# A change to a kernel

A Trainium2 kernel in Tile. Each change is traced through the code before it is run; then its result is given, and at the end why.

## The inputs

From the reference program:

~~~python
kernel_name = 'mk_adj_preln_d2_adj_512_f85b59'
def setup_inputs(seed: int = 0):
    np.random.seed(seed)
    _w = jnp.asarray
    def _rec_inputs():
        import jax
        import jax.numpy as jnp
        _gk = jax.random.key(seed)
        x = -0.0003929 + 0.9999 * jax.random.normal(jax.random.fold_in(_gk, 1), (128, 128, 512), jnp.float32)
        _w = (1.0 + jnp.arange(128, dtype=jnp.float32)) ** -0.5
        _w = _w / _w.mean()
        _pij = jnp.clip(0.0625 * _w[:, None] * _w[None, :], 0.0, 1.0)
        _a = jax.random.uniform(jax.random.fold_in(_gk, 2), (128, 128)) < _pij
        _a = jnp.logical_or(_a, jnp.swapaxes(_a, -1, -2))
        _a = jnp.logical_or(_a, jnp.eye(128, dtype=bool))
        _af = _a.astype(jnp.float32)
        _af = _af * jax.random.uniform(jax.random.fold_in(_gk, 3), (128, 128), jnp.float32, 0.05, 1)
        adj = _af
        return x, adj
    x, adj = _rec_inputs()
    def _L0_gnn_setup():
        import jax, jax.numpy as jnp
        import numpy as np
        B, N, F_IN, F_OUT = (16, 2048, 512, 512)
        key = jax.random.key(seed)
        k1, k2, k3 = jax.random.split(key, 3)
        x = jax.random.normal(k1, (B, N, F_IN), dtype=jnp.float32)
        adj = jax.random.uniform(k2, (N, N), dtype=jnp.float32)
        bound = np.sqrt(6.0 / F_OUT)
        weight = jax.random.uniform(k3, (F_IN, F_OUT), dtype=jnp.float32, minval=-bound, maxval=bound)
        bias = jnp.zeros((F_OUT,), dtype=jnp.float32)
        return {'x': x, 'adj': adj, 'weight': weight, 'bias': bias}
    _L0_gnn_all = _L0_gnn_setup()
    _L0_gnn_in = {k: v for k, v in _L0_gnn_all.items() if k in ('weight', 'bias', )}
    del _L0_gnn_all
    def _L1_gnn_setup():
        import jax, jax.numpy as jnp
        import numpy as np
        B, N, D, H = (4, 2048, 512, 8)
        HD = D // H
        key = jax.random.key(seed)
        ks = jax.random.split(key, 10)
        x = jax.random.normal(ks[0], (B, N, D), dtype=jnp.float32)
        adj = (jax.random.uniform(ks[1], (N, N)) < 0.1).astype(jnp.float32)
        s = 1.0 / np.sqrt(D)
        Wq = jax.random.normal(ks[2], (D, D), dtype=jnp.float32) * s
        Wk = jax.random.normal(ks[3], (D, D), dtype=jnp.float32) * s
        Wv = jax.random.normal(ks[4], (D, D), dtype=jnp.float32) * s
        Wo = jax.random.normal(ks[5], (D, D), dtype=jnp.float32) * s
        bq = jnp.zeros((D,), jnp.float32)
        bk = jnp.zeros((D,), jnp.float32)
        bv = jnp.zeros((D,), jnp.float32)
        bo = jnp.zeros((D,), jnp.float32)
        return {'x': x, 'adj': adj, 'Wq': Wq, 'bq': bq, 'Wk': Wk, 'bk': bk, 'Wv': Wv, 'bv': bv, 'Wo': Wo, 'bo': bo}
    _L1_gnn_all = _L1_gnn_setup()
    _L1_gnn_in = {k: v for k, v in _L1_gnn_all.items() if k in ('Wq', 'bq', 'Wk', 'bk', 'Wv', 'bv', 'Wo', 'bo', )}
    del _L1_gnn_all
    return {
        "x": x,
        "adj": adj,
        "L0_gnn_weight": _L0_gnn_in["weight"],
        "L0_gnn_bias": _L0_gnn_in["bias"],
        "L1_gnn_Wq": _L1_gnn_in["Wq"],
        "L1_gnn_bq": _L1_gnn_in["bq"],
        "L1_gnn_Wk": _L1_gnn_in["Wk"],
        "L1_gnn_bk": _L1_gnn_in["bk"],
        "L1_gnn_Wv": _L1_gnn_in["Wv"],
        "L1_gnn_bv": _L1_gnn_in["bv"],
        "L1_gnn_Wo": _L1_gnn_in["Wo"],
        "L1_gnn_bo": _L1_gnn_in["bo"],
    }
~~~

## The kernel

This version passes the check below.

~~~python
from contextlib import ExitStack
import concourse.bass as bass
import concourse.tile as tile
from concourse import mybir
from concourse.masks import make_identity
from concourse._compat import with_exitstack
F32 = mybir.dt.float32
U16 = mybir.dt.uint16
BF16 = mybir.dt.bfloat16
AF = mybir.ActivationFunctionType
ALU = mybir.AluOpType
AX = mybir.AxisListType
EPS = 1e-5
NEG = 1e9
A11, A12, S1, A22, S2, S3, S4 = range(7)
W11, T1, W21, T2, W22, T3, T4 = range(7)
P1, P5, P2, P6, P3, P7, P4 = PRODUCTS = (
    (A11, W11),
    (S1, T1),
    (A12, W21),
    (S2, T2),
    (S4, W22),
    (S3, T3),
    (A22, T4),
)
LEFT_AT = {A11: 0, A12: 4, S1: 8, A22: 12, S2: 16, S3: 20, S4: 24}
LEFT_MORE = {A12: 28, A22: 31, S1: 34, S4: 37}
RIGHT_AT = {W11: 0, T1: 4, W21: 11, T2: 18, W22: 22, T3: 29, T4: 33}
SLOTS = 40
PARTS = ((0, 8), (8, 16), (16, 24), (24, 32), (32, 40))
def slot_of(left, k, n):
    if not left:
        return RIGHT_AT[k] + n
    return LEFT_AT[k] + n if n < 4 else LEFT_MORE[k] + n - 4
WINOGRAD_LEFT = ((4, 0, 1, True), (1, 1, 3, False), (5, 1, 0, True), (6, 2, 5, True))
WINOGRAD_RIGHT = ((4, 3, 1, True), (1, 1, 0, True), (5, 3, 1, True), (6, 2, 5, True))
PHASES = {
    False: (((2, 2, 0), (0, 0, 1), (1, 1, 2), (3, 6, 3)), ((6, 3, 2), (5, 5, 1)), ((4, 4, 1),)),
    True: (((2, 2, 0), (0, 0, 1), (3, 6, 2), (1, 1, 3)), ((6, 3, 3), (5, 5, 1)), ((4, 4, 1),)),
}
FIRST_LEFT = ((4, 0, 3, False), (5, 2, 3, True), (6, 1, 0, True), (2, 0, 2, False), (1, 1, 3, False))
FIRST_RIGHT = ((4, 0, 3, False), (5, 1, 3, True), (6, 2, 0, True), (1, 0, 1, False), (2, 2, 3, False))
SEVEN = ((3, 6, 0, 0), (0, 5, 0, 1), (2, 3, 0, 2), (1, 0, 0, 3), (4, 4, 1, 0), (5, 2, 1, 1), (6, 1, 1, 2))
def combine_one(engine, t, left, pair, step):
    def twice(n):
        x, y = (slot_of(left, k, n) for k in pair)
        return t[:, x : y + 1 : y - x, :]
    out, x, y, minus = step
    engine.tensor_tensor(twice(out), twice(x), twice(y), ALU.subtract if minus else ALU.add)
@with_exitstack
def kernel_body(
    ctx: ExitStack,
    tc: tile.TileContext,
    x: bass.AP,
    adj: bass.AP,
    w0: bass.AP,
    b0: bass.AP,
    wq: bass.AP,
    bq: bass.AP,
    wk: bass.AP,
    bk: bass.AP,
    wv: bass.AP,
    bv: bass.AP,
    wo: bass.AP,
    bo: bass.AP,
    out: bass.AP,
):
    nc = tc.nc
    B, N, D = x.shape
    P = 128
    H = 8
    HD = D // H
    NC = D // P
    GB = 4
    NG = B // GB
    SCALE = HD ** -0.5
    const = ctx.enter_context(tc.tile_pool(name="const", bufs=1))
    wp = ctx.enter_context(tc.tile_pool(name="wp", bufs=1))
    dp = ctx.enter_context(tc.tile_pool(name="dp", bufs=1, space=bass.MemoryType.DRAM))
    xp = ctx.enter_context(tc.tile_pool(name="xp", bufs=8))
    hp = ctx.enter_context(tc.tile_pool(name="hp", bufs=2))
    op = ctx.enter_context(tc.tile_pool(name="op", bufs=1))
    qp = ctx.enter_context(tc.tile_pool(name="qp", bufs=1))
    ap = ctx.enter_context(tc.tile_pool(name="ap", bufs=1))
    sp = ctx.enter_context(tc.tile_pool(name="sp", bufs=6))
    ps_c = ctx.enter_context(tc.tile_pool(name="ps_c", bufs=1, space=bass.MemoryType.PSUM))
    ps_t = ctx.enter_context(tc.tile_pool(name="ps_t", bufs=2, space=bass.MemoryType.PSUM))
    def halves(out, lhsT, rhs, **flags):
        for y in range(0, P, P // 2):
            nc.tensor.matmul(out[y : y + P // 2], lhsT[:, y : y + P // 2], rhs, **flags)
    def small_bank(name):
        return ps_t.tile([P, 512], F32, tag="bank", name=name)
    bank = {k: ps_c.tile([P, 512], F32, tag=f"bank_{k}", name=f"bank_{k}") for k in ("a0", "a1", "d0", "d1", "b", "c")}
    turn = [0]
    att_buf = [ap.tile([P, H, P], F32, tag=f"att{b}", name=f"att{b}") for b in range(GB + 1)]
    planes_dram = [dp.tile([P, 2, H * P], U16, tag=f"planes_{b}", name=f"planes_{b}") for b in range(GB)]
    h_dram = [dp.tile([P, 2, H * P], U16, tag=f"planes_h_{y}", name=f"planes_h_{y}") for y in range(2)]
    adj_sb, an = (att_buf[2][:, i, :] for i in range(2))
    bias_part = att_buf[4][:, 0:NC, :].rearrange("p c f -> p (c f)")
    ones = att_buf[4][:, NC, :]
    xts, staged = {}, {}
    def source(g, half):
        return staged.get((g, half)) if (g, half) in staged else xts[g, half]
    def load_x(g, halves=(0, 1), stage=False):
        for half in halves:
            if stage:
                slots = op_att.t[:, (LEFT_AT[A11], LEFT_AT[S2])[half] :][:, :8, :]
                t = staged[g, half] = slots.rearrange("p (j c) f -> p j (c f)", j=2)
            else:
                t = xts[g, half] = xp.tile([P, 2, D], F32, tag="xt", name=f"xt_{g}_{half}")
            b = g * GB + 2 * half
            nc.sync.dma_start(t, x[b : b + 2].rearrange("b n f -> n b f"))
    w_sb, w_dram = {}, {}
    w_buf = [wp.tile([P, SLOTS, P], F32, tag=f"w{i}", name=f"w{i}") for i in range(3)]
    class Weight:
        def __init__(self, t):
            self.t = t
        def blocks(self, k):
            return self.t[:, RIGHT_AT[k] : RIGHT_AT[k] + 4, :].rearrange("p (c r) f -> p c (r f)", c=2)
        def slot(self, k, n):
            return self.t[:, slot_of(False, k, n), :]
    def blocks_in_dram(w):
        return w.rearrange("(k c p) (o f) -> k o p c f", p=P, c=2, f=256)
    def load_w(name, w, t, parts=slice(0, 4)):
        w_sb[name] = Weight(t)
        for k, row, column in ((W11, 0, 0), (W21, 1, 0), (T1, 0, 1), (W22, 1, 1))[parts]:
            nc.sync.dma_start(w_sb[name].blocks(k), blocks_in_dram(w)[row, column])
    def keep_w(name):
        w_dram[name] = dp.tile([P, SLOTS, P], F32, tag=f"w_{name}", name=f"wd_{name}")
        nc.sync.dma_start(w_dram[name], w_sb[name].t)
    def load_b(name, b):
        t = const.tile([P, D], F32, name=f"b_{name}")
        nc.sync.dma_start(t, b.partition_broadcast(P))
        return t
    xts[0, 0] = xp.tile([P, 2, D], F32, tag="xt", name="xt_0_0")
    nc.sync.dma_start(adj_sb, adj)
    nc.sync.dma_start(xts[0, 0][:, 0, :], x[0])
    nc.sync.dma_start(xts[0, 0][:, 1, :], x[1])
    load_w("0", w0, w_buf[0], slice(0, 2))
    load_x(0, (1,))
    load_w("0", w0, w_buf[0], slice(2, 4))
    b0_bc = load_b("0", b0)
    load_x(1)
    load_w("q", wq, w_buf[1])
    bqk = const.tile([P, 2, NC], F32, name="bqk")
    with nc.allow_non_contiguous_dma(reason="two bias vectors, once"):
        nc.sync.dma_start(bqk[:, 0, :], bq.rearrange("(c p) -> p c", p=P))
        nc.sync.dma_start(bqk[:, 1, :], bk.rearrange("(c p) -> p c", p=P))
    load_w("k", wk, w_buf[2])
    bo_bc = load_b("o", bo)
    bv_c = const.tile([P, NC], F32, name="bv_c")
    with nc.allow_non_contiguous_dma(reason="one bias vector, once"):
        nc.sync.dma_start(bv_c, bv.rearrange("(c p) -> p c", p=P))
    load_x(2)
    ident = const.tile([P, P], F32, name="ident")
    ident16 = const.tile([P, P], BF16, name="ident16")
    mhalf = const.tile([P, 2], F32, name="mhalf")
    ant = const.tile([P, N], F32, name="ant")
    msk = const.tile([P, N], F32, name="msk")
    warm = const.tile([P, 1], F32, name="warm")
    def constants():
        nc.vector.memset(mhalf, -0.5)
        nc.vector.memset(ones, 1.0)
        nc.scalar.activation(warm, mhalf[:, 0:1], AF.Exp)
        make_identity(nc, ident)
        nc.gpsimd.tensor_copy(ident16, ident)
        deg = const.tile([P, 1], F32, name="deg")
        nc.vector.tensor_reduce(deg, adj_sb, AX.X, ALU.add)
        degc = const.tile([P, 1], F32, name="degc")
        nc.vector.tensor_scalar(degc, deg, 1.1754944e-38, None, ALU.max)
        dis = const.tile([P, 1], F32, name="dis")
        nc.gpsimd.tensor_tensor(dis, degc, mhalf[:, 0:1], ALU.pow)
        pos = const.tile([P, 1], F32, name="pos")
        nc.vector.tensor_scalar(pos, deg, 0.0, None, ALU.is_gt)
        disz = const.tile([P, 1], F32, name="disz")
        nc.vector.tensor_tensor(disz, dis, pos, ALU.mult)
        nc.vector.tensor_scalar(an, adj_sb, disz, None, ALU.mult)
        spin(7)
        pt_an = small_bank("pt_an")
        nc.tensor.transpose(pt_an[:, :N], an, ident)
        ln1(0, 0, (0,))
        nc.vector.tensor_scalar(ant, pt_an[:, :N], disz, None, ALU.mult)
        ln1(0, 0, (1,))
        nc.vector.tensor_scalar(msk, adj_sb, 1.0, NEG, ALU.subtract, ALU.mult)
        gcn_norm(0, 0)
        gcn_norm(0, 1)
    def combine_w(name, engine, steps=(0, 1, 2, 3)):
        t = w_sb[name].blocks
        for k in steps:
            out, x, y, f = (
                (T3, W22, T1, ALU.subtract),
                (T2, T3, W11, ALU.add),
                (T4, W21, T2, ALU.subtract),
                (T1, T1, W11, ALU.subtract),
            )[k]
            engine.tensor_tensor(t(out), t(x), t(y), f)
    INNER = [((T1, W22), step) for step in FIRST_RIGHT[:3]]
    INNER += [((W21, T4), WINOGRAD_RIGHT[0])]
    INNER += [((T1, W22), step) for step in FIRST_RIGHT[3:]]
    INNER += [((W21, T4), step) for step in WINOGRAD_RIGHT[1:]]
    def combine_inner(name, engine, steps=range(9)):
        for k in steps:
            pair, step = INNER[k]
            combine_one(engine, w_sb[name].t, False, pair, step)
    wo_rows = []
    def load_wo():
        for y in range(2):
            t = xp.tile([P, 2, D], F32, tag="xt", name=f"wo_{y}")
            nc.sync.dma_start(t, wo[y * 256 : (y + 1) * 256].rearrange("(c p) f -> p c f", p=P))
            wo_rows.extend((t[:, 0], t[:, 1]))
    def output_bias_part(c):
        part = bias_part
        if c == 0:
            nc.vector.tensor_scalar(part, wo_rows[0], bv_c[:, 0:1], None, ALU.mult)
        else:
            nc.vector.scalar_tensor_tensor(part, wo_rows[c], bv_c[:, c : c + 1], part, ALU.mult, ALU.add)
    def output_bias():
        pb = small_bank("pb")
        nc.tensor.matmul(pb, ones, bias_part, start=True, stop=True)
        nc.vector.tensor_tensor(bo_bc, pb, bo_bc, ALU.add)
    third = att_buf[3][:, 0:NC].rearrange("p c f -> p (c f)")
    class Norm:
        def __init__(self, src, name):
            self.src = src
            self.st = sp.tile([P, 2, 6], F32, tag="st", name=f"st_{name}")
            self.mv = sp.tile([P, 2, 2], F32, tag="mv", name=f"mv_{name}")
            self.ve = sp.tile([P, 2], F32, tag="ve", name=f"ve_{name}")
            self.rs = sp.tile([P, 2], F32, tag="rs", name=f"rs_{name}")
            self.nb = sp.tile([P, 2], F32, tag="nb", name=f"nb_{name}")
        def statistics(self, j):
            nc.vector.bn_stats(self.st[:, j, :], self.src[:, j, :])
            nc.vector.bn_aggr(self.mv[:, j, :], self.st[:, j, :])
        def scale(self, js):
            c = slice(js[0], js[-1] + 1)
            nc.gpsimd.tensor_scalar(self.ve[:, c], self.mv[:, c, 1], EPS, None, ALU.add)
            nc.gpsimd.tensor_tensor(self.rs[:, c], self.ve[:, c], mhalf[:, c], ALU.pow)
            for j in js:
                nc.gpsimd.tensor_scalar(
                    self.nb[:, j : j + 1], self.mv[:, j, 0:1], self.rs[:, j : j + 1], -1.0, ALU.mult, ALU.mult
                )
    def normalised(src, j, norm, name, start=False):
        rs, nb = norm.rs, norm.nb
        if start:
            h = third
        else:
            h = hp.tile([P, D], F32, tag="h", name=name)
        nc.scalar.activation(h, src[:, j, :], AF.Relu, bias=nb[:, j : j + 1], scale=rs[:, j : j + 1])
        return h
    def add_bias(t, bias, src=None, engine=nc.gpsimd):
        src = t if src is None else src
        engine.tensor_tensor(t, src, bias.unsqueeze(1).to_broadcast([P, t.shape[1], D]), ALU.add)
    class Operands:
        def __init__(self, name):
            self.t = op.tile([P, SLOTS, P], F32, tag=name, name=name)
        def blocks(self, i):
            return self.t[:, LEFT_AT[i] : LEFT_AT[i] + 4, :].rearrange("p (c j) n -> p c j n", c=2)
        def slot(self, i, n):
            return self.t[:, slot_of(True, i, n), :]
        def blocks_of(self, b):
            half, j = divmod(b, 2)
            first = LEFT_AT[S1 if half else A11]
            return self.t[:, first + j : first + 8 : 2, :]
        def combine(self, engine, inner=True, then=None, within=None):
            t, then, within = self.blocks, then or engine, within or engine
            engine.tensor_tensor(t(S3), t(A11), t(S1), ALU.subtract)
            engine.tensor_tensor(t(S1), t(S1), t(A22), ALU.add)
            then.tensor_tensor(t(S2), t(S1), t(A11), ALU.subtract)
            then.tensor_tensor(t(S4), t(A12), t(S2), ALU.subtract)
            if inner:
                for step in FIRST_LEFT:
                    combine_one(within, self.t, True, (S1, S4), step)
                for step in WINOGRAD_LEFT:
                    combine_one(within, self.t, True, (A12, A22), step)
    op_mix, op_norm, op_att = (Operands(f"op_{k}") for k in "aho")
    tail = []
    class Projection:
        def __init__(self, a, w, region, weights_stay, first=None, inner=True, whole=None):
            self.a, self.w, self.region, self.stay, self.first = a, w, region, weights_stay, first
            self.inner, self.whole = inner, whole if inner else None
        def matmul(self, out, left, right, start):
            lhsT, rhs = (right, left) if self.stay else (left, right)
            halves(out, lhsT, rhs, start=start, stop=True, skip_group_check=True)
        def product(self, out, product, fresh):
            i, k = product
            out = out.rearrange("p (r f) -> p r f", r=2)
            left, right = self.left.blocks(i), self.right.blocks(k)
            for c in range(2):
                for r in range(2):
                    start = fresh and c == 0 and r == 0
                    if self.stay:
                        self.matmul(out[:, r], left[:, c], right[:, c, r * P : (r + 1) * P], start)
                    else:
                        self.matmul(out[:, r], left[:, c, r, :], right[:, c, :], start)
        def seven(self, product, fresh, banks):
            i, k = product
            for x, y, b, place in (s for c in banks for s in SEVEN if s[2] == c):
                self.matmul(
                    bank[f"d{b}"][:, place * P : (place + 1) * P],
                    self.left.slot(i, x),
                    self.right.slot(k, y),
                    fresh and place == 0,
                )
        def phase(self, out, product, n):
            i, k = product
            for m, (x, y, place) in enumerate(PHASES[self.stay][n]):
                self.matmul(
                    out[:, place * P : (place + 1) * P],
                    self.left.slot(i, x),
                    self.right.slot(k, y),
                    n == 0 and m == 0,
                )
        def cut(self, half, y):
            t = self.region(half, y)
            return t.rearrange("p r (j f) -> p j r f" if self.stay else "p j (r f) -> p j r f", f=P)
        def add(self, dst, src, f=ALU.add):
            nc.vector.tensor_tensor(dst, dst, src, f)
        @staticmethod
        def two(d0, d1):
            return bass.AP(d0.tensor, d0.offset, [d0.ap[0], [d1.offset - d0.offset, 2], d0.ap[-1]])
        def diagonal(self, dst):
            return self.two(dst[:, 0, 0, :], dst[:, 1, 1, :])
        def across(self, dst):
            return self.two(*((dst[:, 1, 0, :], dst[:, 0, 1, :])[:: 1 if self.stay else -1]))
        def read(self, half, y, src):
            t = self.region(half, y)
            nc.vector.tensor_tensor(t, src.rearrange("p (r f) -> p r f", r=2), t, ALU.add)
        def read_first(self, half, y, src):
            if self.first is None:
                self.read(half, y, src)
            else:
                self.first(self.region(half, y), src.rearrange("p (r f) -> p r f", r=2), y)
        def seven_parts(self, half, y):
            dst = self.cut(half, y)
            diagonal = self.diagonal(dst)
            m = [bank[f"d{b}"].rearrange("p (s f) -> p s f", f=P) for b in range(2)]
            columns = m[0][:, 0:2].unsqueeze(2).to_broadcast([P, 2, 2, P])
            return dst, diagonal, m, columns
        def read_columns(self, half, y, first=False):
            dst, _, _, columns = self.seven_parts(half, y)
            if first and self.first is not None:
                self.first(dst.rearrange("p j r f -> p r j f"), columns, y)
            else:
                self.add(dst.rearrange("p j r f -> p r j f"), columns)
        def read_three(self, half, y, n):
            _, diagonal, m, _ = self.seven_parts(half, y)
            if n == 0:
                self.add(diagonal, m[1][:, 0:1].to_broadcast([P, 2, P]))
            else:
                self.add(diagonal, m[1][:, 1:3])
        def read_across(self, half, y, column):
            dst, _, m, _ = self.seven_parts(half, y)
            if not self.stay:
                if column == 0:
                    self.add(self.across(dst), m[0][:, 2:4])
            elif column == 0:
                self.add(dst[:, 1, 0], m[0][:, 3])
            else:
                self.add(dst[:, 0, 1], m[0][:, 2])
        def read_minus(self, half, y):
            _, diagonal, m, _ = self.seven_parts(half, y)
            self.add(diagonal, m[0][:, 2:4], ALU.subtract)
        def read_phase(self, half, y, src, n, part=(0, 1)):
            dst, m = self.cut(half, y), src.rearrange("p (s f) -> p s f", f=P)
            if n == 0:
                self.add(self.diagonal(dst), m[:, 1:4:2] if self.stay else m[:, 1:3])
            elif n == 1:
                if 0 in part:
                    self.add(self.across(dst), m[:, 2:4])
                if 1 in part:
                    self.add(dst[:, 0], m[:, 0:2])
            else:
                self.add(dst[:, 1], m[:, 1:2].to_broadcast([P, 2, P]))
        def read_others(self):
            self.read_across(0, 1, 0)
            self.read_minus(0, 1)
            self.read_across(0, 1, 1)
        def step(self, n):
            a, inner = bank[f"a{turn[0]}"], self.inner
            t, m = self.region(1, 0), bank["c"]
            left = tail.pop(0) if n in (1, 2) and tail else None
            if n == 0:
                self.left, self.right = self.a(), w_sb[self.w]
                self.product(a, P1, True)
                self.read_first(0, 0, a)
            elif n == 1:
                if inner:
                    self.seven(P5, True, (0,))
                else:
                    self.product(bank["d0"], P5, True)
                if left:
                    left[0]()
                if inner:
                    self.seven(P5, True, (1,))
            elif n == 2:
                if inner:
                    self.phase(bank["b"], P2, 0)
                else:
                    self.product(bank["b"], P2, True)
                if left:
                    left[0]()
            elif n == 3:
                self.product(a, P6, False)
                self.read_first(0, 1, a)
            elif n == 4:
                if inner:
                    self.phase(bank["b"], P2, 1)
                    if self.whole:
                        self.phase(m, P4, 0)
                    self.seven(P3, False, (1, 0))
                    self.read_phase(0, 0, bank["b"], 1, (0,))
                    if self.whole:
                        self.whole(t[:, 0, :], m[:, P : 3 * P], 0)
                        self.whole(t[:, 1, P:], m[:, 3 * P :], 1)
                        self.add(t[:, 0, :P], m[:, :P])
                else:
                    self.product(bank["d0"], P3, False)
            elif n == 5 and self.whole:
                self.phase(m, P4, 1)
                self.product(a, P7, False)
                self.whole(t[:, 1, :P], m[:, 3 * P :], 1)
                self.add(t[:, 1, :P], m[:, P : 2 * P])
                self.read_others()
                self.add(t[:, 0, :], a[:, : 2 * P])
                self.add(t[:, 1, P:], a[:, 3 * P :])
                turn[0] = 1 - turn[0]
            elif n == 5:
                self.product(a, P7, False)
                reads = [lambda: self.read_first(1, 0, a), lambda: self.read(1, 1, a)]
                for f in reads if self.stay else reads[::-1]:
                    f()
                turn[0] = 1 - turn[0]
            elif self.whole:
                self.phase(bank["b"], P2, 2)
                self.phase(m, P4, 2)
                self.read_phase(0, 0, bank["b"], 2)
                a = bank[f"a{1 - turn[0]}"]
                self.add(t[:, 1, :P], a[:, 2 * P : 3 * P])
                self.read(1, 1, a)
                self.read_phase(1, 0, m, 2)
            elif inner:
                self.phase(bank["b"], P2, 2)
                self.phase(bank["c"], P4, 0)
                self.read_phase(0, 0, bank["b"], 2)
                self.read_phase(1, 0, bank["c"], 0)
                for k in (1, 2):
                    tail.append(
                        (
                            lambda k=k: self.phase(bank["c"], P4, k),
                            lambda k=k: self.read_phase(1, 0, bank["c"], k),
                        )
                    )
            else:
                self.product(bank["c"], P4, True)
                self.read(1, 0, bank["c"])
            if n == 2:
                if inner:
                    self.read_phase(0, 0, bank["b"], 0)
                else:
                    self.read(0, 0, bank["b"])
            if left:
                left[1]()
        def rest(self, n):
            inner = self.inner
            if n == 1:
                if inner:
                    self.read_columns(1, 1, True)
                else:
                    self.read_first(1, 1, bank["d0"])
            elif n == 2 and inner:
                self.read_three(1, 1, 0)
                self.read_across(1, 1, 0)
                self.read_three(1, 1, 1)
                self.read_across(1, 1, 1)
                self.read_minus(1, 1)
            elif n == 4:
                if inner:
                    self.read_three(0, 1, 0)
                    self.read_phase(0, 0, bank["b"], 1, (1,))
                    self.read_three(0, 1, 1)
                    self.read_columns(0, 1)
                    if not self.whole:
                        self.read_others()
                else:
                    self.read(0, 1, bank["d0"])
        def steps(self):
            steps = [[lambda n=n: self.step(n), lambda n=n: self.rest(n)] for n in range(7)]
            return steps
    scale1, op_a, op_h, op_o = {}, {}, {}, {}
    hs = {}
    def ln1(g, half, js=(0, 1), ready=None):
        if (g, half) not in scale1:
            scale1[g, half] = Norm(source(g, half), f"1_{g}_{half}")
        for j in js:
            scale1[g, half].statistics(j)
        if ready is None or ready:
            scale1[g, half].scale(ready or js)
    def gcn_norm(g, b):
        half, j = divmod(b, 2)
        hs[g, b] = normalised(source(g, half), j, scale1[g, half], f"h_{g}_{b}", g == 1 and b == 2)
    def gcn_mix(g, b):
        if b == 0:
            op_a[g] = op_att if g == 1 else op_mix
        h = hs.pop((g, b))
        pa = small_bank(f"pa_{g}_{b}")
        for c in range(NC):
            halves(pa[:, c * P : (c + 1) * P], h[:, c * P : (c + 1) * P], ant, start=True, stop=True)
        src = pa.rearrange("p (c n) -> p c n", c=NC)
        if g == 1 and b < 2:
            nc.vector.tensor_copy(op_a[g].blocks_of(b), src)
        else:
            nc.scalar.copy(op_a[g].blocks_of(b), src)
    def gcn_operands(g):
        op_a[g].combine(nc.vector if g < 3 else nc.gpsimd, g > 1, within=nc.gpsimd)
    def gcn_residual(g, half, js=(0, 1)):
        if (g, half) in staged:
            t = xts[g, half] = xp.tile([P, 2, D], F32, tag="xt", name=f"xt_{g}_{half}")
            add_bias(t, b0_bc, staged[g, half])
        else:
            add_bias(xts[g, half][:, js[0] : js[-1] + 1, :], b0_bc)
    def residual_projection(g, a, w, inner):
        def region(half, y):
            return xts[g, half][:, :, y * 256 : (y + 1) * 256]
        return Projection(a, w, region, False, None, inner).steps()
    def gcn_weight(g):
        return residual_projection(g, lambda: op_a[g], "0", g > 1)
    def gcn_weight_plain(b):
        half, j = divmod(b, 2)
        w = w_sb["0"].blocks
        out = bank[("d0", "d1", "b", "c")[b]]
        for y, rows in enumerate(((w(W11), w(W21)), (w(T1), w(W22)))):
            for c in range(NC):
                block = ((A11, A12), (S1, A22))[half][c // 2]
                halves(
                    out[:, y * 256 : (y + 1) * 256],
                    op_a[0].slot(block, 2 * (c % 2) + j),
                    rows[c // 2][:, c % 2, :],
                    start=(c == 0),
                    stop=(c == NC - 1),
                )
        t = xts[0, half][:, j, :]
        nc.vector.tensor_tensor(t, out, t, ALU.add)
    def spin(n):
        for _ in range(n):
            nc.tensor.matmul(bank["a1"][:, :P], ones, ones, start=True, stop=True)
    scale2 = {}
    def ln2(g, half, js=(0, 1), ready=None):
        if (g, half) not in scale2:
            scale2[g, half] = Norm(xts[g, half], f"2_{g}_{half}")
        for j in js:
            scale2[g, half].statistics(j)
        if ready is None or ready:
            scale2[g, half].scale(ready or js)
    def norm_h(g, b):
        half, j = divmod(b, 2)
        hs[g, b] = normalised(xts[g, half], j, scale2[g, half], f"h2_{g}_{b}", g == 0 and b == 2)
    def transpose_h(g, b):
        if b == 0:
            op_h[g] = op_mix if g == NG - 1 else op_norm
        h2 = hs.pop((g, b))
        pt = small_bank(f"pt_{g}_{b}")
        planes = pt.bitcast(BF16).rearrange("p (z c n) -> p z c n", z=2, c=NC)
        words = h2.bitcast(BF16).rearrange("n (c f z) -> n z c f", c=NC, z=2)
        for z in range(2):
            for c in range(NC):
                for y in range(0, P, P // 2):
                    nc.tensor.transpose(planes[y : y + P // 2, z, c, :], words[:, z, c, y : y + P // 2], ident16)
        nc.scalar.copy(
            op_h[g].blocks_of(b).bitcast(U16).rearrange("p c (n z) -> p c n z", z=2),
            pt.bitcast(U16).rearrange("p (z c n) -> p c n z", z=2, c=NC),
        )
    def h_planes(g, half):
        t = qs[g - 1][:, 2 * half : 2 * half + 2, :].bitcast(U16)
        return t.rearrange("n c f -> n (c f)")
    def split_h(g, b):
        half, j = divmod(b, 2)
        h2 = hs.pop((g, b)).bitcast(U16).rearrange("n (c f z) -> n z c f", c=NC, z=2)
        planes = h_planes(g, half).rearrange("n (z c j f) -> n z c j f", z=2, c=NC, j=2)
        nc.scalar.copy(planes[:, :, :, j, :], h2)
    def write_h(g, half):
        nc.sync.dma_start(h_dram[half], h_planes(g, half).rearrange("n (z f) -> n z f", z=2))
    def turn_h(g, half):
        op_h[g] = op_norm
        first = LEFT_AT[S1 if half else A11]
        blocks = op_norm.t.bitcast(U16)[:, first : first + 8, :]
        nc.sync.dma_start_transpose(out=blocks, in_=h_dram[half].rearrange("n z f -> (n z) f"))
    def attention_operands(g):
        op_h[g].combine(nc.vector if g < 2 else nc.gpsimd, g > 0, within=nc.gpsimd)
    def attention_residual(g, half):
        add_bias(xts[g, half], bo_bc, engine=nc.gpsimd if g else nc.vector)
    qs, ks, vs = {}, {}, {}
    def qk(g, i):
        nm, store = (("q", qs), ("k", ks))[i]
        def region(half, y):
            if g not in store:
                store[g] = qp.tile([P, NC, GB * P], F32, tag=nm, name=f"{nm}_{g}")
            return store[g][:, 2 * y : 2 * y + 2, half * 256 : (half + 1) * 256]
        def first(dst, src, y):
            for r in range(2):
                oc = 2 * y + r
                nc.scalar.activation(dst[:, r], src[:, r], AF.Identity, bias=bqk[:, i, oc : oc + 1], scale=1.0)
        def part(dst, src, r):
            nc.scalar.activation(dst, src, AF.Identity, bias=bqk[:, i, r : r + 1], scale=1.0)
        return Projection(lambda: op_h[g], nm, region, True, first, g > 0, part if i == 1 else None).steps()
    def values(g):
        def region(half, y):
            if g not in vs:
                vs[g] = qp.tile([P, GB, D], F32, tag="v", name=f"v_{g}")
            return vs[g][:, 2 * half : 2 * half + 2, y * 256 : (y + 1) * 256]
        def first(dst, src, y):
            nc.scalar.copy(dst, src)
        return Projection(lambda: op_h[g], "v", region, False, first, g > 0).steps()
    maxima, sums = {}, {}
    def att_of(g, b):
        return att_buf[(b - g) % (GB + 1)]
    def turned_in_place(g, b):
        return g == NG - 1 or (g, b) in ((0, 2), (0, 3), (NG - 2, 3))
    def scores(g, b):
        cols = slice(b * P, (b + 1) * P)
        if b == 3:
            pair = [small_bank(f"pss_{g}_{b}_{p}") for p in range(2)]
        else:
            pair = [bank[k] for k in (("b", f"a{1 - turn[0]}") if b == 1 else ("d0", "d1"))]
        pss = [t.rearrange("q (c k) -> q c k", c=NC) for t in pair]
        for c in range(NC):
            for p in range(2):
                rows = slice(p * HD, (p + 1) * HD)
                nc.tensor.matmul(pss[p][:, c, :], qs[g][rows, c, cols], ks[g][rows, c, cols], start=True, stop=True)
        for p in range(2):
            dst = att_of(g, b)[:, p * NC : (p + 1) * NC, :]
            if masked_apart(g, b):
                nc.scalar.activation(dst, pss[p], AF.Copy, scale=SCALE)
            else:
                mask = msk.unsqueeze(1).to_broadcast([P, NC, P])
                nc.vector.scalar_tensor_tensor(dst, pss[p], SCALE, mask, ALU.mult, ALU.add)
    def masked_apart(g, b):
        return b == 3 and g < NG - 1
    def add_mask(g, b):
        att = att_of(g, b)
        nc.gpsimd.tensor_tensor(att, att, msk.unsqueeze(1).to_broadcast([P, H, P]), ALU.add)
    def row_max(g, b):
        nmx = maxima[g, b] = sp.tile([P, H], F32, tag="nmx", name=f"nmx_{g}_{b}")
        nc.vector.tensor_reduce(nmx, att_of(g, b), AX.X, ALU.max, negate=True)
    def exponentials(g, b, first, last):
        att, nmx = att_of(g, b), maxima[g, b]
        if first == 0:
            sums[g, b] = sp.tile([P, H], F32, tag="sm", name=f"sm_{g}_{b}")
        sm = sums[g, b]
        for h in range(first, last):
            nc.scalar.activation(
                att[:, h, :], att[:, h, :], AF.Exp, bias=nmx[:, h : h + 1], scale=1.0, accum_out=sm[:, h : h + 1]
            )
    def softmax_end(g, b):
        att = att_of(g, b)
        rsm = sp.tile([P, H], F32, tag="rsm", name=f"rsm_{g}_{b}")
        nc.vector.reciprocal(rsm, sums.pop((g, b)))
        if g == 1 or g == 0 and b >= 2:
            for h in range(H):
                nc.scalar.activation(att[:, h, :], att[:, h, :], AF.Identity, bias=0.0, scale=rsm[:, h : h + 1])
        else:
            nc.gpsimd.tensor_tensor(att, att, rsm.unsqueeze(2).to_broadcast([P, H, P]), ALU.mult)
    def split_att(g, b):
        halves = att_of(g, b).bitcast(U16).rearrange("q h (k z) -> q z (h k)", z=2)
        planes = att_of(g, b - 1).bitcast(U16).rearrange("q h k -> q (h k)").rearrange("q (z j) -> q z j", z=2)
        nc.scalar.copy(planes, halves)
        nc.sync.dma_start(planes_dram[b], planes)
    def turn_att(g, b):
        nc.sync.dma_start_transpose(out=att_of(g, b - 1).bitcast(U16), in_=planes_dram[b].rearrange("q z j -> (q z) j"))
    def transpose_att(g, b):
        att = att_of(g, b)
        for p in range(2):
            pt = small_bank(f"paT_{g}_{b}_{p}")
            for c in range(NC):
                nc.tensor.transpose(pt[:, c * P : (c + 1) * P], att[:, p * NC + c, :], ident)
            dst = att[:, p * NC : (p + 1) * NC, :].rearrange("k c q -> k (c q)")
            nc.scalar.copy(dst, pt)
    def attend(g, b):
        if g not in op_o:
            op_o[g] = op_norm if g == NG - 1 else op_att
        aT = att_of(g, b if turned_in_place(g, b) else b - 1)
        if b == 2 or b == 3:
            po = small_bank(f"po_{g}_{b}")
        else:
            po = bank["b" if b == 0 else f"a{1 - turn[0]}"]
        for c in range(NC):
            for p in range(2):
                h = 2 * c + p
                nc.tensor.matmul(
                    po[p * HD : (p + 1) * HD, c * P : (c + 1) * P],
                    vs[g][:, b, h * HD : (h + 1) * HD],
                    aT[:, p * NC + c, :],
                    start=True,
                    stop=True,
                )
        nc.scalar.copy(op_o[g].blocks_of(b), po.rearrange("p (c n) -> p c n", c=NC))
    def output_operands(g):
        op_o[g].combine(nc.vector if g == NG - 1 else nc.gpsimd, g < NG - 1, nc.gpsimd)
    def attention_out(g):
        inner = g < NG - 1
        return residual_projection(g, lambda: op_o[g], "o" if inner else "o last", inner)
    def store_half(g, half, cols=slice(0, D)):
        b = g * GB + 2 * half
        nc.sync.dma_start(out[b : b + 2].rearrange("b n f -> n b f")[:, :, cols], xts[g, half][:, :, cols])
    plan = {}
    def at(slot, place, f, *args):
        plan.setdefault((slot, place), []).append((f, *args))
    for t in range(-1, NG + 1):
        last = t == NG - 1
        if 0 <= t - 1 < NG - 1:
            g = t - 1
            for first, final, place, f, *args in (
                ("W1", "-Y6", "W5", turn_att, 0),
                ("W4b", "-Y6b", "W1b", split_att, 1),
                ("W5", "-Y3", "W2", exponentials, 2, 0, H // 2),
                ("W6", "-Y4", "W3", exponentials, 2, H // 2, H),
                ("Q2c", "-Y5b", "W4b", softmax_end, 2),
                ("Q1", "-Y5", "W5", exponentials, 3, 0, H // 2),
                ("Q2", "-Y6", "W6", exponentials, 3, H // 2, H),
                ("Q0", "Q1", "Q0", turn_att, 1),
                ("Q4b", "Q0b", "Q0b", softmax_end, 3),
                ("Q4b", "Q0b", "Q3b", split_att, 2),
                ("Q6b", "Q2", "Q5b", split_att, 3),
                ("K1", "Q2", "K0", turn_att, 2),
                ("K3", "Q5", "K2", turn_att, 3),
            ):
                place = first if t == 1 else final if last else place
                if f in (split_att, turn_att) and turned_in_place(g, args[0]):
                    continue
                at(t - place.startswith("-"), place.strip("-"), f, g, *args)
            if t == 1:
                at(1, "K3", transpose_att, g, 2)
                at(1, "K5", transpose_att, g, 3)
            elif last:
                at(t, "K1", transpose_att, g, 3)
            for b in (2, 3, 0, 1):
                at(t, "V0", attend, g, b)
        if t == 0:
            at(0, "Q0b", ln2, 1, 0)
            at(0, "Q1b", ln2, 1, 1)
            at(0, "K6", norm_h, 1, 0)
            at(0, "K6", norm_h, 1, 1)
            at(1, "W0", transpose_h, 1, 0)
            at(1, "W0", norm_h, 1, 2)
            at(1, "W1", transpose_h, 1, 1)
            at(1, "W1", norm_h, 1, 3)
            at(1, "W2", transpose_h, 1, 2)
            at(1, "W3", transpose_h, 1, 3)
            at(1, "W4b", attention_operands, 1)
            at(2, "Q5", attention_residual, 1, 0)
            at(2, "K1", attention_residual, 1, 1)
        elif 1 <= t + 1 < NG and t >= 0:
            g = t + 1
            at(t, "K0b" if g < NG - 1 else "Q0b", ln2, g, 0)
            at(t, "K6b" if g < NG - 1 else "Q3b", ln2, g, 1)
            if g == NG - 1:
                places = ("Q3", "Q4", "Q5", "Q5", "Q6", "Q6", "K1", "K2", "K2")
                steps = ((norm_h, 0), (norm_h, 1), (transpose_h, 0), (norm_h, 2), (transpose_h, 1), (norm_h, 3))
                steps += ((transpose_h, 2), (transpose_h, 3))
            else:
                places = ("K6", "K6", "V0b", "V1c", "V1c", "V2", None, None, "Y5")
                steps = ((norm_h, 0), (norm_h, 1), (norm_h, 2), (norm_h, 3), (split_h, 2), (split_h, 3))
                for half in range(2):
                    at(t, ("V1", "V2b")[half], write_h, g, half)
                    at(t, ("V5", "Y1b")[half], turn_h, g, half)
            for place, (f, b) in zip(places, steps):
                at(t, place, f, g, b)
            at(t, places[8], attention_operands, g)
            at(t + 1, "Q3", attention_residual, g, 0)
            at(t + 1, "Q4", attention_residual, g, 1)
        if 1 < t <= NG:
            at(t, "Y3" if t == NG else "Q3" if last else "W3", store_half, t - 2, 1)
        if 3 <= t + 2 < NG:
            at(t, "W0b" if t > 1 else "W0", load_x, t + 2, (0,), t > 1)
            at(t, "W1" if t > 1 else "W0", load_x, t + 2, (1,), t > 1)
        if 2 <= t + 2 < NG:
            g = t + 2
            if t > 0:
                at(t, "Q0b", ln1, g, 0, (0,), ())
                at(t, "Q1b", ln1, g, 0, (1,), (0, 1))
                at(t, "Q3b", ln1, g, 1)
            places = (("Q3", "Q5"), ("Q4", "Q6"), ("Q5b", "K1"), ("Q6", "K2"))
            for b, (norm, mix) in enumerate(places):
                at(t, norm, gcn_norm, g, b)
                at(t, mix, gcn_mix, g, b)
            at(t, "K2" if t > 0 else "V1b", gcn_operands, g)
            at(t, "Q6" if t > 1 else "Y1" if t > 0 else "K3", gcn_residual, g, 0)
            at(t, "K1" if t > 1 else "Y2" if t > 0 else "K3", gcn_residual, g, 1)
        if 0 <= t < NG:
            g = t
            for b in (0, 1, 3, 2):
                at(t, "V0", scores, g, b)
            if t > 0:
                at(t, "V0", output_operands, t - 1)
                for b in range(2 if t < NG - 2 else 0):
                    at(t, "V0", split_h, t + 1, b)
            at(t, "V1b", row_max, g, 0)
            at(t, "V3b", exponentials, g, 0, 0, H // 2)
            at(t, "V4b", exponentials, g, 0, H // 2, H)
            at(t, "V6", softmax_end, g, 0)
            if last:
                at(t, "V5b", row_max, g, 1)
                at(t, "V5b", exponentials, g, 1, 0, H // 2)
                at(t, "V6", exponentials, g, 1, H // 2, H)
                at(t, "Y1b", softmax_end, g, 1)
                at(t, "Y2", transpose_att, g, 0)
                at(t, "Y4", transpose_att, g, 1)
            else:
                if t > 0:
                    at(t, "V3b", row_max, g, 1)
                    at(t, "Y1", exponentials, g, 1, 0, H // 2)
                    at(t, "Y2", exponentials, g, 1, H // 2, H)
                    at(t, "Y4", softmax_end, g, 1)
                else:
                    at(t, "V4b", row_max, g, 1)
                    at(t, "V5b", exponentials, g, 1, 0, H // 2)
                    at(t, "V6", exponentials, g, 1, H // 2, H)
                    at(t + 1, "W1b", softmax_end, g, 1)
                at(*((t, "Y3b") if t > 0 else (1, "W1")), split_att, g, 0)
                at(t, "V6b", row_max, g, 2)
                at(*((t, "Y1") if t > 0 else (1, "W0")), add_mask, g, 3)
                at(*((t, "Y3b" if g == NG - 2 else "Y6b") if t > 0 else (1, "W6b")), row_max, g, 3)
        if last:
            g = t
            at(t, "Y0", row_max, g, 2)
            at(t + 1, "W0", combine_w, "o last", nc.gpsimd)
            at(t, "Y1", exponentials, g, 2, 0, H)
            at(t, "Y1b", row_max, g, 3)
            at(t, "Y2b", softmax_end, g, 2)
            at(t, "Y3", exponentials, g, 3, 0, H)
            at(t, "Y4b", softmax_end, g, 3)
            at(t, "Y6", transpose_att, g, 2)
            at(t + 1, "W0", transpose_att, g, 3)
            for b in range(GB):
                at(t + 1, "W0", attend, g, b)
            at(t + 1, "W0", output_operands, g)
            at(t + 1, "Y4", store_half, g, 0, slice(0, 256))
            at(t + 1, "Y5", store_half, g, 0, slice(256, 512))
            at(t + 1, "Y6", store_half, g, 1, slice(256, 512))
    uses, reading = [], [-1]
    for t in range(1, NG + 1):
        uses += ["0"] if t + 1 < NG else []
        uses += ["q", "v"] if t < NG else []
        uses += ["o" if t < NG else "o last"]
    def reload_w(n, part):
        if n >= len(uses):
            return
        name = uses[n]
        if name == "o last":
            if part == len(PARTS) - 1:
                load_w(name, wo, w_buf[n % 2])
            return
        if part == 0:
            w_sb[name] = Weight(w_buf[n % 2])
        some = slice(*PARTS[part])
        nc.sync.dma_start(w_sb[name].t[:, some, :], w_dram[name][:, some, :])
    def reloads_of(t):
        when = {
            "W": ((t, "W6"), (t, "Q1"), (t, "K3"), (t, "K3"), (t, "K3")),
            "Q": ((t, "K4"), (t, "K4"), (t, "K6"), (t, "V0"), (t, "V0")),
            "V": ((t, "V3"), (t, "Y0"), (t, "Y2"), (t, "Y2"), (t, "Y3")),
            "Y": ((t, "Y5"), (t + 1, "W0"), (t + 1, "W0"), (t + 1, "W0"), (t + 1, "W3" if t + 1 < NG - 1 else "Q5")),
        }
        if t == 1:
            when["Q"] = ((1, "K3"),) * len(PARTS)
        for kind in "WQVY":
            if kind == "W" and t + 1 == NG or kind in "QV" and t == NG:
                continue
            reading[0] += 1
            for part, place in enumerate(when[kind]):
                at(*place, reload_w, reading[0] + 2, part)
    def block(t, kind, g, dense_of):
        dense = dense_of(g) if 0 <= g < NG else None
        for n in range(7):
            for place, part in ((f"{kind}{n}", 0), (f"{kind}{n}b", 1), (f"{kind}{n}c", 2)):
                for f, *args in plan.get((t, place), ()):
                    f(*args)
                if dense is not None and part < len(dense[n]):
                    dense[n][part]()
    def prologue():
        constants()
        spin(6)
        gcn_mix(0, 0)
        gcn_mix(0, 1)
        ln1(0, 1)
        combine_w("0", nc.vector, (0, 1, 2))
        gcn_residual(0, 0, (0,))
        gcn_norm(0, 2)
        gcn_weight_plain(0)
        gcn_residual(0, 0, (1,))
        gcn_mix(0, 2)
        gcn_norm(0, 3)
        ln1(1, 0)
        ln1(1, 1)
        gcn_weight_plain(1)
        gcn_residual(0, 1)
        gcn_mix(0, 3)
        gcn_norm(1, 0)
        gcn_norm(1, 1)
        gcn_weight_plain(2)
        gcn_mix(1, 0)
        gcn_norm(1, 2)
        gcn_mix(1, 1)
        gcn_norm(1, 3)
        for b in (2, 3):
            gcn_mix(1, b)
        for half in range(2):
            gcn_residual(1, half)
        ln2(0, 0)
        gcn_operands(1)
        gcn_weight_plain(3)
        combine_w("0", nc.vector, (3,))
        ln2(0, 1)
        for n, product in enumerate(gcn_weight(1)):
            if n == 1:
                norm_h(0, 0)
                norm_h(0, 1)
            elif n == 2:
                transpose_h(0, 0)
                norm_h(0, 2)
            elif n == 3:
                transpose_h(0, 1)
                norm_h(0, 3)
                ln1(2, 0)
                combine_w("q", nc.gpsimd)
            elif n == 4:
                transpose_h(0, 2)
                ln1(2, 1)
            elif n == 5:
                transpose_h(0, 3)
                attention_operands(0)
            product[0]()
            product[1]()
        load_w("v", wv, op_att.t)
        load_wo()
        for n in range(4):
            at(0, f"Q{n}b", combine_w, "k", nc.vector, (n,))
            at(0, f"K{n}b", combine_w, "v", nc.vector, (n,))
            at(0, f"V{(1, 2, 3, 5)[n]}b", output_bias_part, n)
        at(0, "Q0", combine_inner, "0", nc.gpsimd)
        at(0, "Q2", keep_w, "0")
        at(0, "K0", combine_inner, "q", nc.gpsimd)
        at(0, "K2", keep_w, "q")
        at(0, "V1", combine_inner, "v", nc.gpsimd, range(4))
        at(0, "V5", combine_inner, "v", nc.gpsimd, (4, 5))
        at(1, "W0", combine_inner, "v", nc.gpsimd, (6, 7, 8))
        at(1, "W0", keep_w, "v")
        at(1, "W0", load_w, "o", wo, op_att.t)
        at(0, "V0", combine_inner, "k", nc.gpsimd)
        at(1, "Q3c", combine_w, "o", nc.gpsimd)
        at(1, "Q5", combine_inner, "o", nc.gpsimd)
        at(1, "K3", keep_w, "o")
        at(1, "W0", output_bias)
        at(1, "K1c", attention_residual, 0, 0)
        at(1, "K2c", attention_residual, 0, 1)
    with tc.manual_schedule(
        engines={
            mybir.EngineType.PE,
            mybir.EngineType.DVE,
            mybir.EngineType.Activation,
            mybir.EngineType.Pool,
            mybir.EngineType.SP,
        }
    ):
        prologue()
        for t in range(1, NG + 1):
            reloads_of(t)
        for t in range(NG + 1):
            if t > 0:
                block(t, "W", t + 1, gcn_weight)
            if t < NG:
                block(t, "Q", t, lambda g: qk(g, 0))
                block(t, "K", t, lambda g: qk(g, 1))
                block(t, "V", t, values)
            block(t, "Y", t - 1, attention_out)
            if 0 < t < NG:
                store_half(t - 1, 0)
            elif t == NG:
                store_half(t - 1, 1, slice(0, 256))
_INS = [
    "x",
    "adj",
    "L0_gnn_weight",
    "L0_gnn_bias",
    "L1_gnn_Wq",
    "L1_gnn_bq",
    "L1_gnn_Wk",
    "L1_gnn_bk",
    "L1_gnn_Wv",
    "L1_gnn_bv",
    "L1_gnn_Wo",
    "L1_gnn_bo",
]
_OUTS = [((128, 128, 512), "float32")]
def kernel(**inputs):
    import numpy as _np
    import concourse.bacc as _bacc
    import concourse.tile as _tile
    from concourse import mybir as _mybir
    from concourse.bass_utils import run_bass_kernel_spmd as _run
    nc = _bacc.Bacc("TRN2", target_bir_lowering=False, num_devices=1)
    arrays, args = {}, []
    for name in _INS:
        a = _np.ascontiguousarray(inputs[name])
        arrays[f"in_{name}_dram"] = a
        args.append(nc.dram_tensor(f"in_{name}_dram", a.shape, _mybir.dt.from_np(a.dtype), kind="ExternalInput").ap())
    for i, (shape, dtype) in enumerate(_OUTS):
        dt = _mybir.dt.from_np(_np.dtype(dtype))
        args.append(nc.dram_tensor(f"out_{i}_dram", shape, dt, kind="ExternalOutput").ap())
    with _tile.TileContext(nc) as tc:
        kernel_body(tc, *args)
    r = _run(nc, [arrays], core_ids=[0])
    got = tuple(r.results[0][f"out_{i}_dram"] for i in range(len(_OUTS)))
    return got[0]
~~~

## The check

Each version is built for the chip and then run in the instruction-level simulator with its race detector on. The run must end, and the outputs must be finite and agree with the reference within bounds. A version can fail by a data race, a semaphore race, a deadlock, NaN or inf, wrong values, a read of memory that it has not written, or a refusal by the build. The simulator fills memory that was never written with NaN and refuses most reads of bytes that still belong to an earlier tile. Tile gives a tile its slot at its first write; tiles of one tag take their slots in the order in which the code first writes them, while other ready work may be reordered; a deadlock over slots is found when the kernel is built.

## Change 1, to the kernel above

~~~diff
--- before.py
+++ after.py
@@ -708,15 +708,15 @@
         if 0 <= t - 1 < NG - 1:
             g = t - 1
             for first, final, place, f, *args in (
-                ("W1", "-Y6", "W5", turn_att, 0),
-                ("W4b", "-Y6b", "W1b", split_att, 1),
+                ("W5", "-Y6", "W5", turn_att, 0),
+                ("W6b", "-Y6b", "W1b", split_att, 1),
                 ("W5", "-Y3", "W2", exponentials, 2, 0, H // 2),
                 ("W6", "-Y4", "W3", exponentials, 2, H // 2, H),
-                ("Q2c", "-Y5b", "W4b", softmax_end, 2),
+                ("Q4c", "-Y5b", "W4b", softmax_end, 2),
                 ("Q1", "-Y5", "W5", exponentials, 3, 0, H // 2),
                 ("Q2", "-Y6", "W6", exponentials, 3, H // 2, H),
                 ("Q0", "Q1", "Q0", turn_att, 1),
-                ("Q4b", "Q0b", "Q0b", softmax_end, 3),
+                ("Q6c", "Q0b", "Q0b", softmax_end, 3),
                 ("Q4b", "Q0b", "Q3b", split_att, 2),
                 ("Q6b", "Q2", "Q5b", split_att, 3),
                 ("K1", "Q2", "K0", turn_att, 2),
@@ -738,13 +738,13 @@
             at(0, "Q1b", ln2, 1, 1)
             at(0, "K6", norm_h, 1, 0)
             at(0, "K6", norm_h, 1, 1)
-            at(1, "W0", transpose_h, 1, 0)
-            at(1, "W0", norm_h, 1, 2)
-            at(1, "W1", transpose_h, 1, 1)
-            at(1, "W1", norm_h, 1, 3)
-            at(1, "W2", transpose_h, 1, 2)
-            at(1, "W3", transpose_h, 1, 3)
-            at(1, "W4b", attention_operands, 1)
+            at(0, "V4", transpose_h, 1, 0)
+            at(0, "V4", norm_h, 1, 2)
+            at(0, "V5", transpose_h, 1, 1)
+            at(0, "V5", norm_h, 1, 3)
+            at(1, "W0", transpose_h, 1, 2)
+            at(1, "W1", transpose_h, 1, 3)
+            at(1, "W2b", attention_operands, 1)
             at(2, "Q5", attention_residual, 1, 0)
             at(2, "K1", attention_residual, 1, 1)
         elif 1 <= t + 1 < NG and t >= 0:
@@ -811,10 +811,10 @@
                     at(t, "Y4", softmax_end, g, 1)
                 else:
                     at(t, "V4b", row_max, g, 1)
-                    at(t, "V5b", exponentials, g, 1, 0, H // 2)
-                    at(t, "V6", exponentials, g, 1, H // 2, H)
-                    at(t + 1, "W1b", softmax_end, g, 1)
-                at(*((t, "Y3b") if t > 0 else (1, "W1")), split_att, g, 0)
+                    at(t + 1, "W2", exponentials, g, 1, 0, H // 2)
+                    at(t + 1, "W3", exponentials, g, 1, H // 2, H)
+                    at(t + 1, "W4c", softmax_end, g, 1)
+                at(*((t, "Y3b") if t > 0 else (1, "W1c")), split_att, g, 0)
                 at(t, "V6b", row_max, g, 2)
                 at(*((t, "Y1") if t > 0 else (1, "W0")), add_mask, g, 3)
                 at(*((t, "Y3b" if g == NG - 2 else "Y6b") if t > 0 else (1, "W6b")), row_max, g, 3)
@@ -948,7 +948,7 @@
         at(1, "Q3c", combine_w, "o", nc.gpsimd)
         at(1, "Q5", combine_inner, "o", nc.gpsimd)
         at(1, "K3", keep_w, "o")
-        at(1, "W0", output_bias)
+        at(1, "W0c", output_bias)
         at(1, "K1c", attention_residual, 0, 0)
         at(1, "K2c", attention_residual, 0, 1)
     with tc.manual_schedule(
~~~

### Trace

1. The diff, in order.
 - Group-0 table, first column: `turn_att` 0 moves W1 to W5 and `split_att` 1 moves W4b to W6b (att buffers, `planes_dram`). `softmax_end` 2 moves Q2c to Q4c and `softmax_end` 3 moves Q4b to Q6c (buffers 2 and 3, tags "sm", "rsm").
 - `transpose_h(1, 0)` and `(1, 1)`, with `norm_h(1, 2)` and `(1, 3)`, move to slot 0, V4 and V5. `transpose_h(1, 2)` and `(1, 3)` move to W0 and W1, and `attention_operands(1)` to W2b (`op_norm`, tag "h", PSUM tag "bank").
 - `exponentials(0, 1)` moves to W2 and W3 of slot 1, `softmax_end(0, 1)` to W4c, `split_att(0, 0)` to W1c.
 - `output_bias` moves from W0 to W0c (`att_buf[4]`, `bo_bc`, one small bank).

2. Are the new "c" places executed? `block` walks `(f"{kind}{n}", 0), (f"{kind}{n}b", 1), (f"{kind}{n}c", 2)` for n 0 to 6. It runs the plan entries before testing `part < len(dense[n])`, and `dense[n]` has two entries. W0c, W1c, W4c, Q4c and Q6c all run, after part b of their step. No hook is lost.

3. Buffers of group 0: `att_buf[(b - g) % (GB + 1)]` gives b=0..3 buffers 0..3, and b-1 for b=0 gives buffer 4. Buffer 4 also holds `bias_part` and `ones`. Does a plane copy overwrite them before the bias is made? `output_bias` is at W0c and `split_att(0, 0)` at W1c, the first writer of buffer 4 in this slot. `output_bias_part` writes at V1b, V2b, V3b, V5b of slot 0. The matmul therefore precedes the ACT overwrite in program order, and the tile dependency on `att_buf[4]` carries the WAR wait across engines.

4. Is `bo_bc` complete before its readers? `attention_residual(0, 0)` is at (1, K1c) and `(0, 1)` at (1, K2c), far after W0c. The other uses of `bo_bc` are in slots 2 and up. That order holds.

5. Group 0, b=0. `softmax_end(0, 0)` at (0, V6), `split_att` reads buffer 0 and writes buffer 4 at (1, W1c), then stores to `planes_dram[0]`. `turn_att` at (1, W5) loads buffer 4 from it. If `turn_att` had stayed at W1 it would precede the split; it moved to W5, so the DRAM bytes are written first. `attend(0, 0)` reads buffer 4 at (1, V0).

6. Group 0, b=1. `row_max` at (0, V4b) makes `maxima[0, 1]`. `exponentials` for heads 0..3 at W2 allocates `sums[0, 1]`, heads 4..7 follow at W3, and `softmax_end` pops it at W4c. `split_att(0, 1)` at W6b reads buffer 1 and writes buffer 0, whose last reader was `split_att(0, 0)` at W1c. `turn_att(0, 1)` at Q0 comes next and fills buffer 0 for `attend(0, 1)` at V0. No step reads unnormalised rows.

7. Group 0, b=2 and b=3. b=2: exponentials W5 and W6, normalisation Q4c, `transpose_att` K3. b=3: `add_mask` W0, `row_max` W6b, exponentials Q1 and Q2, normalisation Q6c, `transpose_att` K5. The split and turn hooks for both are skipped by `turned_in_place`. Each scaling remains before its transpose.

8. Slots of `sp` (6 per tag). "nmx" sees 0_0, 0_1, 0_2, 0_3 before any group 1 tile. "sm" is first written at V3b, W2, W5, Q1, and each is popped by V6, W4c, Q4c, Q6c. At most two "sm" tiles of group 0 live together (0_2 and 0_3). There is no wait on a later release.

9. The bold move: `transpose_h(1, 0)` at (0, V4) sets `op_h[1] = op_norm` and writes it, while `values(0)` still reads `op_h[0]`, also `op_norm`. Which slots? `blocks_of(0)` has first = `LEFT_AT[A11]` = 0, so slots 0, 2, 4, 6; `blocks_of(1)` at V5 takes 1, 3, 5, 7. These are A11 (0..3) and A12 (4..7). For `values(0)`, inner is `g > 0` = False, so: n=0 P1 uses A11, n=1 P5 uses S1 (8..11), n=2 P2 uses A12, n=3 P6 uses S2 (16..19), n=4 P3 uses S4 (24..27), n=5 P7 uses S3 (20..23), n=6 P4 uses A22 (12..15). After the V4 hook nothing reads 0..7. The products of n=0 and n=2 were issued before it and the copy waits for them by the tile dependency.

10. Does a deferred product still read A11 or A12? `tail.append` happens only in the `elif inner:` branch, and inner is False for group 0, so no deferred product exists. The blocks Q and K of slot 0 also end before V. `self.left` is bound at n=0 to the same `op_norm` object, so reassigning `op_h[1]` changes nothing.

11. The second half: `blocks_of(2)` and `(3)` cover slots 8..15, S1 and A22. A22 is read at V6, and these writes stand at (1, W0) and (1, W1), after it. Putting them at V5 would have hit A22, but they are not there.

12. `attention_operands(1)` at W2b follows the transpose at W1. It writes S3, S1, S2, S4, one slot each of A12 and A22, and the extra slots on DVE and GpSimd; all `values(0)` reads are past. First reader is `qk(1, 0)` at Q0.

13. Tag "h", two slots: `norm_h(1, 0)` and `(1, 1)` at (0, K6). At V4 the transpose hook is appended before `norm_h(1, 2)`, so h of b=0 is read before the third tile is written; V5 repeats this for b=1 and `norm_h(1, 3)`. The pair is consumed at W0 and W1. Group 2's `gcn_norm` tiles use Q3..Q6 of slot 0 and are consumed by K2; group 3's start at (1, Q3). No cycle. Statistics for `norm_h(1, 2)` come from `ln2(1, 1)` at (0, Q1b), and `xts[1, 1]` is unchanged until slot 2.

14. PSUM: small banks are `pss_0_3_0`, `pss_0_3_1` at V0, then `pt_1_0`, `pt_1_1`, `pt_1_2`, `pb` and `pt_1_3`. Each is evacuated by a hook at its own place before the tile two places on needs the slot. `values(0)` uses only "a", "b", "c" and "d0", which are separate banks. The Trainium skill's PSUM page says a first-flag write clears bits only in its own 2 KiB bank, so the open accumulations in "a" and "d0" are not touched by transposes at V4 and V5.

15. Operand legality: every call is the same function with unchanged shapes and engines; only places differ. `softmax_end(0, 1)` still takes the GpSimd branch on SBUF operands.

16. Weighing: no access was found unordered or too early. The riskiest new access is the write of `op_norm` slots 0..7 at V4 and V5 under `values(0)`; it is closed by the product order P1, P5, P2, P6, P3, P7, P4 with inner False. The next is buffer 4, closed by W0c before W1c. The forecast is that the version passes.

Verdict before the run: it passes the check (chance of passing: 94 in 100).

### Result

The version passed the check. It also gave the right result on a Trainium2 chip.

## Why change 1 passed

A near version read memory that it had not written, or went out of bounds:

~~~text
RuntimeError: Attempt to read data for DRAM tensor planes_0_98 accessed memory that's uninitialized
~~~

From that version to this one:

~~~diff
--- before.py
+++ after.py
@@ -709,5 +709,5 @@
             g = t - 1
             for first, final, place, f, *args in (
-                ("W1", "-Y6", "W5", turn_att, 0),
+                ("W5", "-Y6", "W5", turn_att, 0),
                 ("W6b", "-Y6b", "W1b", split_att, 1),
                 ("W5", "-Y3", "W2", exponentials, 2, 0, H // 2),
~~~

`turn_att(0, 0)` reads `planes_dram[0]`, and for that read only `split_att(0, 0)` fills it, through `nc.sync.dma_start(planes_dram[b], planes)`. Change 1 moves that writer to `(1, "W1c")`. `block` runs place `W1` before `W1b` and `W1c`, so a reader left at `W1` would be issued before any write to that DRAM tile. The line `("W5", "-Y6", "W5", turn_att, 0)` puts the reader four steps after the writer, still ahead of `attend` at V0.

The near version differs in that line alone and keeps `"W1"`. Its message, an uninitialized read of `planes_0_98`, names the tile built as `planes_{b}` with b=0. In the kernel before the change both hooks sat at `W1`. The split was appended on the loop pass t=0 and the turn on pass t=1, so the plan list itself placed the write first. Moving the split to `W1c` removed that protection.

The deciding rule comes from the code: hooks run in place order, then append order, and Tile makes a read depend on a write only if that write is already traced. The message confirms the missing write.

The early `transpose_h` hooks are safe because `values(0)` reads A11 at n=0 and A12 at n=2, before V4, and A22 (slots 12..15) is overwritten only from W0 on.

The trace in hindsight. Step 5 decided the DRAM order: it placed `split_att` at W1c and `turn_att` at W5, and stated that a turn left at W1 "would precede the split", which is exactly the near version's failure. Step 16 ranks the `op_norm` write as riskiest and does not list this pair, though step 5 had closed it. The pass agrees with steps 9 to 11 on slots 0..7 and 8..15, with the "h" and small-bank order of steps 13 and 14, and with W0c before W1c for buffer 4 in step 3. The chip result was also right for this version. No step rests on left-out lines.

To carry over. When a schedule change moves a hook that writes a DRAM scratch tile, compare its new place, including the b and c parts and the append order within one place, with the hook that reads the tile back.
